# A change to a kernel

A Trainium2 kernel in raw Bass. Each change is traced through the code before it is run; then its result is given, and at the end why.

## The inputs

From the reference program:

~~~python
kernel_name = 'mk_flamingo_gated_d1_seqx_r8_94e512'
~~~

The reference program's inputs, by name, type and shape:

~~~text
x: float32 [16, 128, 128]
ctx_768: float32 [16, 120, 96]
g_xattn: float32 [1]
g_ffn: float32 [1]
L0_xattn_ln1_g: float32 [128]
L0_xattn_ln1_b: float32 [128]
L0_xattn_ln2_g: float32 [96]
L0_xattn_ln2_b: float32 [96]
L0_xattn_Wq: float32 [128, 128]
L0_xattn_bq: float32 [128]
L0_xattn_Wk: float32 [96, 128]
L0_xattn_bk: float32 [128]
L0_xattn_Wv: float32 [96, 128]
L0_xattn_bv: float32 [128]
L0_xattn_Wo: float32 [128, 128]
L0_xattn_bo: float32 [128]
L0_ffn_wqkv: float32 [2, 128, 1536]
L0_ffn_q_scale: float32 [2, 64]
L0_ffn_k_scale: float32 [2, 64]
L0_ffn_wo: float32 [2, 512, 128]
L0_ffn_ln_g: float32 [2, 128]
L0_ffn_ln_b: float32 [2, 128]
L0_ffn_w1: float32 [2, 128, 682]
L0_ffn_b1: float32 [2, 682]
L0_ffn_w2: float32 [2, 341, 128]
L0_ffn_b2: float32 [2, 128]
~~~

## The kernel

This version passes the check below. Parts that the changes do not touch are left out, as marked.

~~~python
from contextlib import ExitStack
import numpy as np
import concourse.bass as bass
from concourse import mybir
F32 = mybir.dt.float32
F32R = mybir.dt.float32r
ALU = mybir.AluOpType
ACT = mybir.ActivationFunctionType
AX = mybir.AxisListType
B, N, D = 16, 128, 128
NC, DC = 120, 96
HEADS, DH, W = 8, 64, 64
INNER = HEADS * DH
PAIRS = HEADS // 2
DEPTH = 2
HID = int(D * 4 * 2 / 3)
CH = [(0, 128), (128, 128), (256, HID - 256)]
GB = 4
NG = B // GB
EPS = 1e-5
# ... lines 21 to 23 left out
def tables():
    half = np.arange(0, DH, 2, dtype=np.float32)
    inv = (np.float32(1.0) / np.power(np.float32(10000.0), half / np.float32(DH))).astype(np.float32)
    t = np.arange(N, dtype=np.float32)
# ... lines 28 to 30 left out
    power = ((t - N // 2) / np.float32(W // 2)).astype(np.float32)
# ... lines 32 to 38 left out
    i = np.arange(N)[:, None]
    j = np.arange(N)[None, :]
    mask = np.where((j <= i) & (j >= i - W), 0.0, FAR).astype(np.float32)
    return rot, mask, np.eye(128, dtype=np.float32)
def build(nc, x, ctx_768, pack, small, tabs, wqkv, wo, w1, w2, out):
    ctx = ExitStack()
    with ctx:
        def sb(name, shape, dt=F32):
            return ctx.enter_context(nc.sbuf_tensor(name, shape, dt))
        def sem(name):
            return ctx.enter_context(nc.semaphore(name))
        def sem2(name):
            return [sem(name + "0"), sem(name + "1")]
# ... lines 52 to 54 left out
        class Carve:
            def __init__(self):
                self.at = 0
            def __call__(self, parts, *shape):
                size = int(np.prod(shape))
                v = shared[0:parts, self.at:self.at + size]
# ... lines 61 to 64 left out
        tb = sb("tb", [128, 4 * DH + N + DEPTH * 2 * DH])
        sm = sb("sm", [128, 3 * DEPTH + 6 * DEPTH])
        idn, wqT, wkT, wvT, wo_s, bo_b = (pk_[:, a:a + m] for a, m in ((0, 128), (128, 128), (256, DC + 1), (353, DC), (449, 128), (577, 128)))
# ... lines 68 to 70 left out
        msk = tb[:, 4 * DH:4 * DH + N]
        qks = tb[:, 4 * DH + N:].rearrange("p (l s d) -> p l s d", l=DEPTH, s=2)
        lgb = sm[:, 0:3 * DEPTH].rearrange("p (k l) -> p k l", k=3)
        b1_raw = sm[:, 3 * DEPTH:].rearrange("p (l c) -> p l c", l=DEPTH)
        ones = sb("ones", [128, 128])
        cen = sb("cen", [128, 128])
        epst = sb("epst", [128, 1])
        mark_v, mark_g = sb("mark_v", [128, 8]), sb("mark_g", [128, 1])
        backt = sb("backt", [128, 1])
        eps2t = sb("eps2t", [128, 1])
        tg = sb("tg", [128, 2])
        m_raw, m_s = sb("m_raw", [D, DC + 1]), sb("m_s", [D, DC + 1])
        wvo, bvm, bob, ub = sb("wvo", [DC, D]), sb("bvm", [128, 128]), sb("bob", [128, D]), sb("ub", [DC + 1, 1])
        wqkv_raw = sb("wqkv_raw", [D, DEPTH, 3 * INNER])
        wo_raw = sb("wo_raw", [128, DEPTH, PAIRS, D])
        w1_raw = sb("w1_raw", [D, DEPTH, 2 * HID])
        w2_raw = sb("w2_raw", [128, DEPTH, 3, D])
        b1_all = sb("b1_all", [128, DEPTH, 6])
        ctab = sb("ctab", [128, DEPTH, 2, DH])
        stab = sb("stab", [128, DEPTH, 2, DH])
        w1g = sb("w1g", [D, DEPTH, 2 * HID])
        xt = sb("xt", [N, B, D])
        ct = sb("ct", [NC, B, DC])
        xs = sb("xs", [D, B, N + 1])
# ... lines 95 to 107 stand in the diff
        nmb = sb("nmb", [128, GB])
        xsum = sb("xsum", [128, GB])
        xri = sb("xri", [128, GB])
        xrt = sb("xrt", [128, GB])
        sqr = sb2("sqr", [N, 2 * INNER])
        ss, ssc, lns, rr = (sb2(n, [N, 2 * HEADS]) for n in ("ss", "ssc", "lns", "rr"))
        cs, sn = sb2("cs", [N, 2 * INNER]), sb2("sn", [N, 2 * INNER])
        rT = sb2("rT", [128, 2 * PAIRS, N])
        vv = sb2("vv", [N, INNER])
# ... lines 117 to 119 left out
        oT = sb2("oT", [128, PAIRS, N])
        dsq, lnl, rstd = (sb(n, [D, GB * N]) for n in ("dsq", "lnl", "rstd"))
        gl = sb("gl", [128, 3, 512])
        uu = sb("uu", [128, 3, 512])
        cut = Carve()
        stg = [cut(D, GB, N) for _ in range(NG)]
        ot = [cut(N, GB, D) for _ in range(NG)]
        ps = ctx.enter_context(nc.psum_tensor("ps", [128, 8, 512], F32))
        QB, KB, FB, TQ, TK, SA, SB, OB = range(8)
        HA, HG = (TQ, QB, TQ), (TK, KB, TK)
        Y = slice(0, N)
# ... lines 131 to 148 stand in the diff
            sem(n) for n in ("sqq_done", "sqk_done", "sq_sum", "ss_ready", "ln_done", "r_ready"))
        tq_done, tk_done, aq_done, ak_done, mk_done = (sem(n) for n in ("tq_done", "tk_done", "aq_done", "ak_done", "mk_done"))
        rT_ps, lo_ready, hi_ready, v_ready = (sem(n) for n in ("rT_ps", "lo_ready", "hi_ready", "v_ready"))
        s_ps = sem("s_ps")
        pt_ps = sem("pt_ps")
        nm_done, p_done, ri_ready, pn_ready, pt_ready = (
            sem2(n) for n in ("nm_done", "p_done", "ri_ready", "pn_ready", "pt_ready"))
        o_ps, oT_ready, y_ps, x_upd = (sem(n) for n in ("o_ps", "oT_ready", "y_ps", "x_upd"))
        dev_ps, d2_ready, dv_out, var_ps, lnl_done, rstd_ready, hn_ready = (
            sem(n) for n in ("dev_ps", "d2_ready", "dv_out", "var_ps", "lnl_done", "rstd_ready", "hn_ready"))
        cen_ok = sem("cen_ok")
        g_ps, gl_ready, u_ready, f_acc = (
            [sem(f"{n}{c}") for c in range(3)] for n in ("g_ps", "gl_ready", "u_ready", "f_acc"))
        f_upd = sem("f_upd")
        st_T, ot_ready = sem("st_T"), sem("ot_ready")
        stored = sem("stored")
        ITEMS = DEPTH * B
        GROUPS = ITEMS // GB
        class Item:
            def __init__(self, i):
                self.i = i
                self.layer, self.b = divmod(i, B)
                self.j = i % 2
        def pipeline(step, first, end, before={}):
            for n in range(first, end):
                before.get(n, lambda: None)()
                step(n, lambda d: Item(n + d), lambda d: 0 <= n + d < ITEMS)
# ... lines 176 to 178 left out
        def x_at(n, early):
            g, left = divmod(n + early, GB)
            return g if left == 0 and 0 <= g < NG else None
# ... lines 182 to 186 left out
        def halves(t, b, nb):
            return t[0:64, bass.ds(b, nb), 0:N], t[64:128, bass.ds(b, nb), 1:N + 1]
        @block.sync
        def _(sp):
            sp.dma_start(xt[:, 0:GB, :], x[:, 0:GB, :]).then_inc(ld_x[0], 16)
            sp.dma_start(ct[:, 0:GB, :], ctx_768[:, 0:GB, :]).then_inc(ld_c[0], 16)
            sp.dma_start(xt[:, GB:2 * GB, :], x[:, GB:2 * GB, :]).then_inc(ld_x[1], 16)
            sp.dma_start(ct[:, GB:2 * GB, :], ctx_768[:, GB:2 * GB, :]).then_inc(ld_c[1], 16)
            sp.dma_start(xt[:, 2 * GB:, :], x[:, 2 * GB:, :]).then_inc(ld_x[2], 16)
            sp.dma_start(ct[:, 2 * GB:, :], ctx_768[:, 2 * GB:, :]).then_inc(ld_c[2], 16)
            sp.dma_start(wqkv_raw[:, 0, :], wqkv[:, 0, :]).then_inc(ld_wqkv[0], 16)
            sp.dma_start(wqkv_raw[:, 1, :], wqkv[:, 1, :]).then_inc(ld_wqkv[1], 16)
            for g in range(NG):
                sp.wait_ge(ot_ready, g + 1)
                sp.dma_start(out[:, g * GB:(g + 1) * GB, :], ot[g][:]).then_inc(stored, 16)
            sp.wait_ge(stored, 16 * NG)
        @block.gpsimd
        def _(pool):
            pool.dma_start(tb[:], tabs).then_inc(ld_tabs, 16)
            T = nc.gpsimd.tensor_tensor
            pool.wait_ge(ld_tabs, 16)
            for l in range(DEPTH):
                T(ctab[:, l, :, :], rott[:, 0:2, :], qks[:, l, :, :], ALU.mult).then_inc(tab_done, 1)
# ... lines 210 to 224 stand in the diff
                T(bob[:], bob[:], tg[:, 0:1].to_broadcast([128, D]), ALU.mult).then_inc(bob_ready, 1)
                pool.wait_ge(bob_ready, 1)
            def add_bias(g):
                pool.wait_ge(x_zx, GB * g + GB)
                xg = xt[:, g * GB:(g + 1) * GB, :]
                T(xg, xg, bob[:].unsqueeze(1).to_broadcast([128, GB, D]), ALU.add).then_inc(x_b, 1)
            def normalise(m, a):
                pool.wait_ge(ri_ready[a], m.i + 1)
                T(pp[m.j][:, a, :, :], pp[m.j][:, a, :, :],
                  pri[m.j][:, a * 4:a * 4 + 4].unsqueeze(2).to_broadcast([128, PAIRS, 128]), ALU.mult).then_inc(pn_ready[a], 1)
            def rotate(m, s):
                part = slice(s * INNER, (s + 1) * INNER)
                pool.wait_ge((tq_done, tk_done)[s], m.i + 1)
                T(cs[m.j][:, part], cs[m.j][:, part], sn[m.j][:, part], ALU.add).then_inc((aq_done, ak_done)[s], 1)
            def unit_k(m):
# ... lines 240 to 242 left out
                T(k, k, rr[m.j][:, HEADS:2 * HEADS].unsqueeze(2).to_broadcast([128, HEADS, DH]), ALU.mult).then_inc(mk_done, 1)
            def clamped(m):
                pool.wait_ge(sq_sum, m.i + 1)
                nc.gpsimd.tensor_scalar(ssc[m.j][:], ss[m.j][:], 1e-24, None, ALU.max).then_inc(ss_ready, 1)
            def normed_h(G):
                pool.wait_ge(rstd_ready, G + 1)
                h = hn[:, G % NG * GB:(G % NG + 1) * GB, :].rearrange("p b n -> p (b n)")
                T(h, h, rstd[:], ALU.mult).then_inc(hn_ready, 1)
# ... lines 251 to 260 stand in the diff
                    clamped(at(3))
                if on(0):
                    normalise(at(0), 1)
                    normalise(at(0), 0)
# ... lines 265 to 271 stand in the diff
            pe.wait_ge(ld_pack, 16)
            mm(ps[:, SA, 0:DC + 1], wqT, wkT, start=True, stop=True).then_inc(m_ps, 1)
            mm(ps[0:DC, SB, 0:D], wvT, wo_s, start=True, stop=True).then_inc(wvo_ps, 1)
            pe.wait_ge(bvm_ready, 1)
            mm(ps[:, TQ, 0:D], bvm[:], wo_s, start=True, stop=True).then_inc(bvo_ps, 1)
            pe.wait_ge(m_ready, 1)
            mm(ps[0:DC + 1, TK, 0:1], m_raw[:], col["b1"], start=True, stop=False)
            mm(ps[0:DC + 1, TK, 0:1], wkT, col["bq"], start=False, stop=True).then_inc(ub_ps, 1)
            def qkv(m, part, bank):
                mm(ps[:, bank, :], xs[:, m.b, 0:N], wqkv_raw[:, m.layer, part * INNER:(part + 1) * INNER],
                   start=True, stop=True).then_inc((q_ps, k_ps, v_ps)[part], 1)
            def project_q(m, n):
                if m.b % GB == 0 and m.layer == 0:
                    pe.wait_ge(x_out, 2 * (m.b // GB) + 2)
# ... lines 286 to 298 left out
            def project_v(m, n):
                pe.wait_ge(lo_ready, min(m.i + 2, ITEMS))
# ... lines 301 to 305 left out
            evacuated = {"tokens_T": (x_x1, 1), "context_T": (x_c1, 1), "queries": (x_u, 1), "values": (x_v, 1),
                         "scores": (x_p, GB), "probs_T": (x_pT, 1), "mixed": (x_res, GB), "out_T": (x_out, 2)}
            before = {
# ... lines 309 to 319 left out
            def bank_free(stage, g):
                if (stage, g) in before:
                    user, h = before[stage, g]
                    done, times = evacuated[user]
                    pe.wait_ge(done, times * (h + 1))
            def own(g):
                return OB if g < 2 else FB
            def tokens_T(g):
# ... lines 328 to 340 stand in the diff
                if g == 0:
                    pe.wait_ge(set_out, 4)
                bank_free("queries", g)
                mm(ps[0:DC + 1, own(g), :], m_s[:], zxT[:], start=True, stop=True).then_inc(x_u_ps, 1)
            def values(g):
                pe.wait_ge(x_c1, g + 1)
                bank_free("values", g)
                for i in range(GB):
                    last = mm(ps[0:NC, FB, i * D:(i + 1) * D], c1T[0:DC, i, :], wvo[:], start=True, stop=True)
                last.then_inc(x_v_ps, 1)
            def x_scores(g):
# ... lines 352 to 354 left out
                for i in range(GB):
                    last = mm(ps[:, own(g), i * NC:(i + 1) * NC], uT[:, i, :], c1T[:, i, :], start=True, stop=True)
                last.then_inc(x_s, 1)
            def probs_T(g):
                pe.wait_ge(x_p, GB * g + GB)
                bank_free("probs_T", g)
                for i in range(GB):
                    last = tr(ps[0:NC, FB, i * N:(i + 1) * N], xp[:, i, :], idn)
                last.then_inc(x_pT_ps, 1)
            def mixed(g):
                pe.wait_ge(x_pT, g + 1)
                pe.wait_ge(x_v, g + 1)
                bank_free("mixed", g)
                for i in range(GB):
                    last = mm(ps[:, own(g), i * D:(i + 1) * D], xpT[:, i, :], xv[:, i, :], start=True, stop=True)
                last.then_inc(x_y_ps, 1)
            def out_T(g):
                pe.wait_ge(x_z2, GB * g + GB)
                bank_free("out_T", g)
                if g == NG - 1:
                    pe.wait_ge(lnl_done, 1)
                for i in range(GB):
# ... lines 377 to 393 stand in the diff
                hg = hn[:, g * GB:(g + 1) * GB, :].rearrange("p b n -> p (b n)")
                if c == 0:
                    pe.wait_ge(hn_ready, G + 1)
                    pe.wait_ge(layer_w1, layer + 1)
                    pe.wait_ge(lo_ready, min(n + 4, ITEMS))
                    pe.wait_ge(hi_ready, min(n + 4, ITEMS))
                    pe.wait_ge(v_ready, min(n + 2, ITEMS))
                elif c == 1:
                    pe.wait_ge(tq_done, min(n + 6, ITEMS))
                    pe.wait_ge(tk_done, min(n + 5, ITEMS))
# ... lines 404 to 409 left out
                mm(ps[0:m, HA[c], :], w1g[:, layer, o:o + m], hg, start=True, stop=True)
                mm(ps[0:m, HG[c], :], w1g[:, layer, HID + o:HID + o + m], hg, start=True, stop=True).then_inc(g_ps[c], 1)
            def back(G, c):
                o, m = CH[c]
                pe.wait_ge(u_ready[c], G + 1)
                if c == 0 and G == 0:
                    pe.wait_ge(x_out, 2 * NG)
                if c == 0 and G > NG:
                    pe.wait_ge(ot_ready, G - NG)
                mm(ps[:, FB, :], w2_raw[0:m, G // NG, c, :], uu[0:m, c, :],
                   start=(c == 0), stop=(c == 2)).then_inc(f_acc[c], 1)
            def row_tiles(t, bank, done):
                for c in range(2 * PAIRS):
                    for u, r in enumerate((slice(0, 64), slice(64, 128))):
                        last = tr(ps[:, bank + u, c * 64:c * 64 + 64], t(c)[r, :], idn[r, r])
                last.then_inc(done, 1)
# ... lines 426 to 437 left out
            def scores_(m):
                pe.wait_ge(lo_ready, m.i + 1)
                pe.wait_ge(hi_ready, m.i + 1)
                if m.i >= 2:
                    pe.wait_ge(pt_ready[0], m.i - 1)
                    pe.wait_ge(pt_ready[1], m.i - 1)
# ... lines 444 to 451 stand in the diff
                        last = mm(ps[:, SA + a, c * 128:(c + 1) * 128], rT[m.j][r, c, :], rT[m.j][r, PAIRS + c, :], start=True, stop=True)
                last.then_inc(s_ps, 1)
            def weights_T(m):
                if m.i + 1 < ITEMS:
                    pe.wait_ge(nm_done[0], m.i + 2)
# ... lines 457 to 459 left out
                    pe.wait_ge(pt_ready[1], m.i)
                pe.wait_ge(pn_ready[0], m.i + 1)
                pe.wait_ge(pn_ready[1], m.i + 1)
                row_tiles(lambda c: pp[m.j][:, c // PAIRS, c % PAIRS, :], SA, pt_ps)
            def attend(m):
# ... lines 465 to 471 stand in the diff
                for c in range(PAIRS):
                    for a in range(2):
                        h = 2 * c + a
                        last = mm(ps[a * 64:a * 64 + 64, OB, c * 128:(c + 1) * 128], vv[m.j][:, h * DH:(h + 1) * DH],
                                  pT[m.j][:, a * PAIRS + c, :], start=True, stop=True)
                last.then_inc(o_ps, 1)
            def out_proj(m):
                pe.wait_ge(oT_ready, m.i + 1)
                for c in range(PAIRS):
                    last = mm(ps[:, OB, Y], wo_raw[:, m.layer, c, :], oT[m.j][:, c, :], start=(c == 0), stop=(c == PAIRS - 1))
                last.then_inc(y_ps, 1)
            def deviation(G):
                g = G % NG
# ... lines 485 to 487 left out
                else:
                    pe.wait_ge(x_res, NG * GB)
                mm(quad(ps[:, FB, :]), cen[:], xs[:, g * GB:(g + 1) * GB, 0:N], start=True, stop=True).then_inc(dev_ps, 1)
            def variance(G):
                pe.wait_ge(dv_out, G + 1)
                mm(ps[:, FB, :], ones[:], dsq[:], start=True, stop=True).then_inc(var_ps, 1)
            def final_T(g):
                pe.wait_ge(f_upd, 2 * (NG + g) + 4)
                if g < NG - 1:
                    pe.wait_ge(lnl_done, NG + g + 2)
                for i in range(GB):
                    last = tr(ps[:, FB, i * 128:(i + 1) * 128], stg[g][:, i, :], idn)
                last.then_inc(st_T, 1)
            def step(n, at, on):
                if (g := x_at(n, 8)) is not None:
# ... lines 503 to 505 left out
                if (g := x_at(n, 13)) is not None:
# ... lines 507 to 511 left out
                if (g := x_at(n, 10)) is not None:
# ... lines 513 to 515 left out
                if (g := x_at(n, 11)) is not None:
# ... lines 517 to 525 left out
                if (g := x_at(n, 9)) is not None:
                    probs_T(g)
                if (g := x_at(n, 12)) is not None:
# ... lines 529 to 537 left out
                if (g := x_at(n, 12)) is not None:
# ... lines 539 to 541 left out
                if (g := x_at(n, 7)) is not None:
                    out_T(g)
                if (G := group_at(n, 9)) is not None and G >= NG:
                    final_T(G - NG)
                if (G := group_at(n, 6)) is not None:
                    back(G, 1)
                if on(3):
# ... lines 549 to 563 stand in the diff
            act.wait_ge(cst_v, 7)
            def squares(m, s):
                act.wait_ge((q_ps, k_ps)[s], m.i + 1)
                A(sqr[m.j][:, s * INNER:(s + 1) * INNER], ps[:, s, :], ACT.Square).then_inc((sqq_done, sqk_done)[s], 1)
            def lengths(m):
                act.wait_ge(ss_ready, m.i + 1)
                A(lns[m.j][:], ssc[m.j][:], ACT.Ln, scale=LN_SCALE).then_inc(ln_done, 1)
                act.wait_ge(ln_done, m.i + 1)
                if m.i >= 2:
                    act.wait_ge(nm_done[0], m.i - 1)
                    act.wait_ge(nm_done[1], m.i - 1)
                A(rr[m.j][:], lns[m.j][:], ACT.Exp, scale=-0.5, bias=backt[:]).then_inc(r_ready, 1)
# ... lines 576 to 588 stand in the diff
                act.wait_ge(x_xT, g + 1)
                if g > 0:
                    act.wait_ge(x_u_ps, g)
                A(zxT[:], ps[:, own(g), :], ACT.Copy).then_inc(x_x1, 1)
            def context_affine(g):
                act.wait_ge(x_cT, g + 1)
                if g > 0:
                    act.wait_ge(x_v_ps, g)
# ... lines 597 to 602 stand in the diff
                    act.wait_ge(x_s, g)
                A(uT[:].rearrange("p b n -> p (b n)"), ps[0:DC + 1, own(g), :], ACT.Identity, bias=ub[:]).then_inc(x_u, 1)
            def exps(g):
                act.wait_ge(x_nm, 2 * g + 2)
                if g > 0:
                    act.wait_ge(x_pT_ps, g)
                    act.wait_ge(x_ri, 2 * g)
                for i in range(GB):
                    A(xp[:, i, :], ps[:, own(g), i * NC:(i + 1) * NC], ACT.Exp, bias=nmb[:, i:i + 1], scale=float(D) ** -0.5,
                      accum_out=xsum[:, i:i + 1]).then_inc(x_p, 1)
            def probs_out(g):
                act.wait_ge(x_pT_ps, g + 1)
                if g > 0:
                    act.wait_ge(x_y_ps, g)
                A(xpT[:].rearrange("p b n -> p (b n)"), ps[0:NC, FB, :], ACT.Copy).then_inc(x_pT, 1)
            def norm_out(g):
# ... lines 619 to 624 stand in the diff
                for t, q in zip(halves(xs, g * GB, GB), (0, 64)):
                    A(t, quad(ps[q:q + 64, FB, :]), ACT.Copy).then_inc(x_out, 1)
            def weights(m, a):
                act.wait_ge(nm_done[a], m.i + 1)
                for c in range(PAIRS):
                    A(pp[m.j][:, a, c, :], pp[m.j][:, a, c, :], ACT.Exp, bias=nm[m.j][:, a * 4 + c:a * 4 + c + 1],
                      scale=-1.0, accum_out=psum_[m.j][:, a * 4 + c:a * 4 + c + 1]).then_inc(p_done[a], 1)
            def weights_out(m, a):
                act.wait_ge(pt_ps, m.i + 1)
                A(pT[m.j][:, :, a * 64:a * 64 + 64], ps[:, SA + a, :].rearrange("p (c n) -> p c n", n=64), ACT.Copy).then_inc(pt_ready[a], 1)
            def heads_out(m):
                act.wait_ge(o_ps, m.i + 1)
                A(oT[m.j][:].rearrange("p c n -> p (c n)"), ps[:, OB, :], ACT.Copy).then_inc(oT_ready, 1)
            def rows_out(m, u):
                act.wait_ge(rT_ps, m.i + 1)
                A(rT[m.j][:, :, u * 64:u * 64 + 64], ps[:, TQ + u, :].rearrange("p (c n) -> p c n", n=64),
                  ACT.Copy).then_inc((lo_ready, hi_ready)[u], 1)
            def dev_square(G):
                act.wait_ge(dev_ps, G + 1)
                A(dsq[:], ps[:, FB, :], ACT.Square).then_inc(d2_ready, 1)
            def dev_rstd(G):
                act.wait_ge(var_ps, G + 1)
                A(lnl[:], ps[:, FB, :], ACT.Ln, bias=epst[:]).then_inc(lnl_done, 1)
# ... lines 648 to 650 left out
                A(rstd[:], lnl[:], ACT.Exp, scale=-0.5).then_inc(rstd_ready, 1)
            def chunk(G, c):
# ... lines 653 to 656 left out
                A(gl[0:m, c, :], ps[0:m, HG[c], :], ACT.Gelu, bias=b1_all[0:m, G // NG, 3 + c:4 + c]).then_inc(gl_ready[c], 1)
            def step(n, at, on):
# ... lines 659 to 664 left out
                if (g := x_at(n, 8)) is not None:
# ... lines 666 to 669 left out
                if (g := x_at(n, 11)) is not None:
# ... lines 671 to 675 left out
                if (g := x_at(n, 6)) is not None:
                    results(g)
                if (g := x_at(n, 7)) is not None:
                    norm_out(g)
                if (G := group_at(n, 5)) is not None:
# ... lines 681 to 687 stand in the diff
                    rows_out(at(3), 1)
                if (g := x_at(n, 13)) is not None:
                    tokens_out(g)
                if on(0):
                    heads_out(at(0))
# ... lines 693 to 703 left out
                if (g := x_at(n, 10)) is not None:
                    exps(g)
            pipeline(step, -15, ITEMS + 4)
        @block.vector
        def _(dve):
            V = nc.vector
            V.memset(ones[:], 1.0 / D).then_inc(cst_v, 1)
            V.memset(epst[:], EPS).then_inc(cst_v, 1)
# ... lines 712 to 714 left out
            V.memset(eps2t[:], EPS * EPS).then_inc(cst_v, 1)
            V.memset(c1T[DC:DC + 1, :, :], 1.0).then_inc(cst_v, 1)
            V.memset(lnxc[:], 0.0).then_inc(cst_v, 1)
            def row(t, b):
                return t[:, bass.ds(b, 1), :].rearrange("p o d -> p (o d)")
            def stats_x(g):
                dve.wait_ge(ld_x[min(g, 2)], 16)
# ... lines 722 to 740 stand in the diff
                dve.wait_ge(m_ps, 1)
                V.tensor_copy(m_raw[:], ps[:, SA, 0:DC + 1]).then_inc(m_ready, 1)
                V.tensor_scalar(m_s[:], ps[:, SA, 0:DC + 1], col["g1"], None, ALU.mult).then_inc(set_out, 1)
                dve.wait_ge(wvo_ps, 1)
                V.tensor_copy(wvo[:], ps[0:DC, SB, 0:D]).then_inc(set_out, 1)
                V.tensor_tensor(cen[:], idn, ones[:], ALU.subtract).then_inc(set_out, 1)
                dve.wait_ge(bvo_ps, 1)
                V.tensor_tensor(bob[:], ps[:, TQ, 0:D], bo_b, ALU.add).then_inc(bob_sum, 1)
# ... lines 749 to 776 stand in the diff
                    dve.wait_ge(x_p, GB * g)
                V.tensor_reduce(nmx[:], ps[:, own(g), 0:GB * NC].rearrange("p (b n) -> p b n", b=GB), AX.X, ALU.max).then_inc(x_nm, 1)
                dve.wait_ge(x_nm, 2 * g + 1)
                V.tensor_scalar(nmb[:], nmx[:], -float(D) ** -0.5, None, ALU.mult).then_inc(x_nm, 1)
            def sums(g):
# ... lines 782 to 784 left out
                V.tensor_scalar(xrt[:], xri[:], tg[:, 0:1], None, ALU.mult).then_inc(x_ri, 1)
            def residual(g):
                dve.wait_ge(x_ri, 2 * g + 2)
                dve.wait_ge(x_b, g + 1)
                dve.wait_ge(x_y_ps, g + 1)
                for i in range(GB):
                    V.scalar_tensor_tensor(out=row(xt, g * GB + i), in0=ps[:, own(g), i * D:(i + 1) * D], scalar=xrt[:, i:i + 1],
                                           in1=row(xt, g * GB + i), op0=ALU.mult, op1=ALU.add).then_inc(x_res, 1)
            def stats_out(g):
                apart(V, x_res, GB * g + GB, 3)
# ... lines 795 to 809 stand in the diff
            def turns(m, s):
                dve.wait_ge((sqq_done, sqk_done)[s], m.i + 1)
                if m.i >= 2:
                    dve.wait_ge(rT_ps, m.i - 1)
                part = slice(s * INNER, (s + 1) * INNER)
                V.tensor_tensor(heads(cs[m.j], s), ps[:, QB + s, :].rearrange("p (h d) -> p h d", d=DH),
                                ctab[:, m.layer, s, :].unsqueeze(1).to_broadcast([128, HEADS, DH]), ALU.mult)
                turned = ps[:, QB + s, :].rearrange("p (h u e) -> p h u e", u=2, e=32)[:, :, ::-1, :]
                V.tensor_tensor(sn[m.j][:, part].rearrange("p (h u e) -> p h u e", u=2, e=32), turned,
                                stab[:, m.layer, s, :].rearrange("p (u e) -> p u e", u=2).unsqueeze(1).to_broadcast([128, HEADS, 2, 32]),
                                ALU.mult).then_inc((tq_done, tk_done)[s], 1)
# ... lines 821 to 824 left out
            def maxima_(m, a):
                dve.wait_ge(r_ready, m.i + 1)
                apart(V, s_ps, m.i + 1, a)
                for c in range(PAIRS):
                    h = 2 * c + a
                    last = V.tensor_tensor_reduce(out=pp[m.j][:, a, c, :], in0=ps[:, SA + a, c * 128:(c + 1) * 128], in1=msk[:],
                                                  scale=rr[m.j][:, h:h + 1], scalar=3e38, op0=ALU.add, op1=ALU.min,
                                                  accum_out=nm[m.j][:, a * 4 + c:a * 4 + c + 1])
                last.then_inc(nm_done[a], 1)
# ... lines 834 to 839 left out
            def attn_residual(m):
                dve.wait_ge(y_ps, m.i + 1)
                for t, q in zip(halves(xs, m.b, 1), (0, 64)):
                    t = t.rearrange("p o n -> p (o n)")
                    V.tensor_tensor(t, ps[q:q + 64, OB, Y], t, ALU.add).then_inc(x_upd, 1)
            def dev_out(G):
                g = G % NG
                dve.wait_ge(d2_ready, G + 1)
                V.tensor_copy(hn[:, g * GB:(g + 1) * GB, :].rearrange("p b n -> p (b n)"), ps[:, FB, :]).then_inc(dv_out, 1)
            def gate(G, c):
# ... lines 850 to 853 left out
                V.scalar_tensor_tensor(out=uu[0:m, c, :], in0=ps[0:m, HA[c], :], scalar=b1_all[0:m, G // NG, c:c + 1],
                                       in1=gl[0:m, c, :], op0=ALU.add, op1=ALU.mult).then_inc(u_ready[c], 1)
            def update(G):
                layer, g = divmod(G, NG)
                dve.wait_ge(f_acc[2], G + 1)
                for t, q in zip(halves(xs, g * GB, GB), (0, 64)):
                    V.scalar_tensor_tensor(out=t if layer + 1 < DEPTH else stg[g][q:q + 64, :, :],
                                           in0=quad(ps[q:q + 64, FB, :]), scalar=lgb[q:q + 64, 2, layer:layer + 1], in1=t,
                                           op0=ALU.add, op1=ALU.add).then_inc(f_upd, 1)
            def result(g):
                dve.wait_ge(st_T, g + 1)
                V.scalar_tensor_tensor(out=ot[g][:].rearrange("p b n -> p (b n)"), in0=ps[:, FB, :], scalar=tg[:, 1:2],
# ... lines 866 to 883 stand in the diff
                    inverse(at(2), 1)
                if (G := group_at(n, 6)) is not None:
                    gate(G, 0)
                    gate(G, 1)
                    gate(G, 2)
                if (g := x_at(n, 9)) is not None:
# ... lines 890 to 892 left out
                if on(5):
                    squared(at(5))
                if on(3):
                    maxima_(at(3), 1)
                if on(2):
# ... lines 898 to 905 stand in the diff
                    maxima(g)
                if on(5):
# ... lines 908 to 918 stand in the diff
    rot, mask, ident = tables()
    f, x_ = "L0_ffn_", "L0_xattn_"
    def column(v):
        return np.pad(v, (0, 128 - v.shape[0]))[:, None]
    def rows(v):
        return np.broadcast_to(v[None], (128,) + v.shape).reshape(128, -1)
    pack = np.concatenate(
        [ident, a[x_ + "Wq"].T, a[x_ + "Wk"].T, a[x_ + "bk"][:, None], a[x_ + "Wv"].T, a[x_ + "Wo"], rows(a[x_ + "bo"])]
# ... lines 927 to 929 left out
    b1 = a[f + "b1"].reshape(DEPTH, 2, HID)
    small = np.concatenate([np.stack([a[f + n] for n in ("ln_g", "ln_b", "b2")]).transpose(2, 0, 1).reshape(D, -1),
                            chunks(b1).transpose(2, 0, 1, 3).reshape(128, -1)], 1)
    tabs = np.concatenate([rot.reshape(N, -1), mask, rows(np.stack([a[f + "q_scale"], a[f + "k_scale"]], 1))], 1)
    given = {
        "x": a["x"].transpose(1, 0, 2), "ctx": a["ctx_768"].transpose(1, 0, 2), "pack": pack, "small": small, "tabs": tabs,
        "wqkv": a[f + "wqkv"].transpose(1, 0, 2), "wo": a[f + "wo"].reshape(DEPTH, PAIRS, 128, D).transpose(2, 0, 1, 3),
        "w1": a[f + "w1"].transpose(1, 0, 2), "w2": chunks(a[f + "w2"].transpose(0, 2, 1)).transpose(2, 0, 3, 1)}
    return {n: np.ascontiguousarray(v, dtype=np.float32) for n, v in given.items()}
def kernel(**inputs):
# ... lines 940 to 946 left out
    args.append(nc.dram_tensor("out_0_dram", (N, B, D), F32, kind="ExternalOutput").ap())
# ... lines 948 to 950 left out
~~~

## The check

Each version is built for the chip and then run in the instruction-level simulator with its race detector on. The run must end, and the outputs must be finite and agree with the reference within bounds. A version can fail by a data race, a semaphore race, a deadlock, NaN or inf, wrong values, a read of memory that it has not written, or a refusal by the build. The simulator fills memory that was never written with NaN and refuses most reads of bytes that still belong to an earlier tile.

## Change 1, to the kernel above

~~~diff
--- before.py
+++ after.py
@@ -95,13 +95,12 @@
         hn = sb("hn", [D, B, N])
         bst = sb("bst", [128, GB, 6])
         cst = sb("cst", [128, GB, 6])
-        mv, cmv = sb("mv", [128, GB, 2]), sb("cmv", [128, GB, 2])
-        lnxc, rxc = sb("lnxc", [128, 2 * GB]), sb("rxc", [128, 2 * GB])
-        mr = sb("mr", [128, GB])
+        mv, cmv = sb("mv", [128, NG, GB, 2]), sb("cmv", [128, NG, GB, 2])
+        lnxc, rxc = sb("lnxc", [128, NG, 2 * GB]), sb("rxc", [128, NG, 2 * GB])
         bst2, mv2 = sb("bst2", [128, GB, 6]), sb("mv2", [128, GB, 2])
         lnv2, r2 = sb("lnv2", [128, GB]), sb("r2", [128, GB])
         cut = Carve()
-        zx, zc = cut(N, GB, D), cut(NC, GB, DC)
+        zx = [cut(N, GB, D) for _ in range(2)]
         zxT, c1T, uT = cut(D, GB * N), cut(DC + 1, GB, NC), cut(DC + 1, GB, N)
         xv, xp, xpT, zo = cut(NC, GB, D), cut(N, GB, NC), cut(NC, GB, N), cut(N, GB, D)
         nmx = sb("nmx", [128, GB])
@@ -131,18 +130,19 @@
         block = ctx.enter_context(nc.Block())
         ld_x, ld_c = ([sem(f"{n}{k}") for k in range(3)] for n in ("ld_x", "ld_c"))
         ld_wqkv = sem2("ld_wqkv")
-        ld_pack, ld_small, ld_tabs, ld_w = (sem(n) for n in ("ld_pack", "ld_small", "ld_tabs", "ld_w"))
+        ld_pack, ld_small, ld_tabs, ld_w1, ld_wo, ld_w2 = (
+            sem(n) for n in ("ld_pack", "ld_small", "ld_tabs", "ld_w1", "ld_wo", "ld_w2"))
         cst_v, tanh_done, tab_done = sem("cst_v"), sem("tanh_done"), sem("tab_done")
         bvm_ready, m_ps, wvo_ps, bvo_ps, ub_ps, m_ready, set_out, bob_sum, bob_ready = (
             sem(n) for n in ("bvm_ready", "mix_ps", "wvo_ps", "bvo_ps", "ub_ps", "m_ready", "set_out", "bob_sum", "bob_ready"))
         b1_ps, b1_done = sem("b1_ps"), sem("b1_done")
-        x_sx, x_mx, x_sc, x_mc, x_ln, x_rs, x_mr, x_zx, x_zc, x_b = (
-            sem(n) for n in ("x_sx", "x_mx", "x_sc", "x_mc", "x_ln", "x_rs", "x_mr", "x_zx", "x_zc", "x_b"))
+        x_sx, x_mx, x_sc, x_mc, x_ln, x_rs, x_cx, x_cc, x_zx, x_zc, x_b = (
+            sem(n) for n in ("x_sx", "x_mx", "x_sc", "x_mc", "x_ln", "x_rs", "x_cx", "x_cc", "x_zx", "x_zc", "x_b"))
         x_xT, x_cT, x_x1, x_c1, x_u_ps, x_u, x_v_ps, x_v = (
             sem(n) for n in ("x_xT", "x_cT", "x_x1", "x_c1", "x_u_ps", "x_u", "x_v_ps", "x_v"))
         x_s, x_nm, x_p, x_ri, x_pT_ps, x_pT, x_y_ps = (
             sem(n) for n in ("x_s", "x_nm", "x_p", "x_ri", "x_pT_ps", "x_pT", "x_y_ps"))
-        x_res, x_st2, x_rs2, x_z2, x_T2, x_out = (sem(n) for n in ("x_res", "x_st2", "x_rs2", "x_z2", "x_T2", "x_out"))
+        x_res, x_st2, x_rs2, x_c2, x_z2, x_T2, x_out = (sem(n) for n in ("x_res", "x_st2", "x_rs2", "x_c2", "x_z2", "x_T2", "x_out"))
         layer_w1 = sem("layer_w1")
         q_ps, k_ps, v_ps = (sem(n) for n in ("q_ps", "k_ps", "v_ps"))
         sqq_done, sqk_done, sq_sum, ss_ready, ln_done, r_ready = (
@@ -210,15 +210,36 @@
                 for u in range(2):
                     T(stab[:, l, :, u * 32:u * 32 + 32], rott[:, 2:4, u * 32:u * 32 + 32],
                       qks[:, l, :, (1 - u) * 32:(1 - u) * 32 + 32], ALU.mult).then_inc(tab_done, 1)
+            def wide(t, parts, n):
+                return t.unsqueeze(2).to_broadcast([parts, GB, n])
             def context_in(g):
-                r = rxc[0:NC, GB:2 * GB]
+                c = ct[:, g * GB:(g + 1) * GB, :]
+                pool.wait_ge(x_mc, GB * g + GB)
+                T(c, c, wide(cmv[0:NC, g, :, 0], NC, DC), ALU.subtract).then_inc(x_cc, 1)
+                pool.wait_ge(x_cc, g + 1)
                 pool.wait_ge(x_rs, g + 1)
-                if g > 0:
-                    pool.wait_ge(x_cT, g)
-                T(mr[0:NC, :], cmv[0:NC, :, 0], r, ALU.mult).then_inc(x_mr, 1)
-                T(zc[:], ct[:, g * GB:(g + 1) * GB, :], r.unsqueeze(2).to_broadcast([NC, GB, DC]), ALU.mult).then_inc(x_mr, 1)
-                pool.wait_ge(x_mr, 2 * g + 2)
-                T(zc[:], zc[:], mr[0:NC, :].unsqueeze(2).to_broadcast([NC, GB, DC]), ALU.subtract).then_inc(x_zc, 1)
+                T(c, c, wide(rxc[0:NC, g, GB:2 * GB], NC, DC), ALU.mult).then_inc(x_zc, 1)
+            def normed(g):
+                z = zx[g % 2]
+                pool.wait_ge(x_mx, GB * g + GB)
+                if g > 1:
+                    pool.wait_ge(x_xT, g - 1)
+                T(z[:], xt[:, g * GB:(g + 1) * GB, :], wide(mv[:, g, :, 0], N, D), ALU.subtract).then_inc(x_cx, 1)
+                pool.wait_ge(x_cx, g)
+                pool.wait_ge(x_rs, g + 1)
+                T(z[:], z[:], wide(rxc[:, g, 0:GB], N, D), ALU.mult).then_inc(x_zx, GB)
+            def stack_in(g):
+                pool.wait_ge(x_st2, 2 * GB * g + 2 * GB)
+                pool.wait_ge(x_T2, g)
+                T(zo[:], xt[:, g * GB:(g + 1) * GB, :], wide(mv2[:, :, 0], N, D), ALU.subtract).then_inc(x_c2, 1)
+                pool.wait_ge(x_c2, g)
+                pool.wait_ge(x_rs2, 2 * g + 2)
+                T(zo[:], zo[:], wide(r2[:], N, D), ALU.mult).then_inc(x_z2, GB)
+            def scaled_w1():
+                pool.wait_ge(ld_w1, 16)
+                pool.wait_ge(ld_small, 16)
+                for l in range(DEPTH):
+                    T(w1g[:, l, :], w1_raw[:, l, :], lgb[:, 0, l:l + 1].to_broadcast([D, 2 * HID]), ALU.mult).then_inc(layer_w1, 1)
             def bias_gated():
                 pool.wait_ge(tanh_done, 1)
                 pool.wait_ge(bob_sum, 1)
@@ -251,10 +272,20 @@
             def step(n, at, on):
                 if on(2):
                     unit_k(at(2))
-                if (g := x_at(n, 11)) is not None:
-                    context_in(g)
+                if n == -11:
+                    context_in(0)
+                    context_in(1)
+                    normed(1)
+                if n == -9:
+                    bias_gated()
                 if (g := x_at(n, 8)) is not None:
                     add_bias(g)
+                if n == -8:
+                    context_in(2)
+                    normed(2)
+                    context_in(3)
+                    normed(3)
+                    scaled_w1()
                 if (G := group_at(n, 7)) is not None:
                     normed_h(G)
                 if on(3):
@@ -265,7 +296,9 @@
                 if on(3):
                     rotate(at(3), 0)
                     rotate(at(3), 1)
-            pipeline(step, -11, ITEMS + 4, before={-9: bias_gated})
+                if (g := x_at(n, 7)) is not None and g > 0:
+                    stack_in(g)
+            pipeline(step, -11, ITEMS + 4)
         @block.tensor
         def _(pe):
             mm, tr = nc.tensor.matmul, nc.tensor.transpose
@@ -328,13 +361,13 @@
                 pe.wait_ge(x_zx, GB * g + GB)
                 bank_free("tokens_T", g)
                 for i in range(GB):
-                    last = tr(ps[:, own(g), i * N:(i + 1) * N], zx[:, i, :], idn)
+                    last = tr(ps[:, own(g), i * N:(i + 1) * N], zx[g % 2][:, i, :], idn)
                 last.then_inc(x_xT, 1)
             def context_T(g):
                 pe.wait_ge(x_zc, g + 1)
                 bank_free("context_T", g)
                 for i in range(GB):
-                    last = tr(ps[0:DC, FB, i * NC:(i + 1) * NC], zc[:, i, :], idn[0:NC, 0:NC])
+                    last = tr(ps[0:DC, FB, i * NC:(i + 1) * NC], ct[:, g * GB + i, :], idn[0:NC, 0:NC])
                 last.then_inc(x_cT, 1)
             def queries(g):
                 pe.wait_ge(x_x1, g + 1)
@@ -377,17 +410,24 @@
                     last = tr(ps[:, FB, i * N:(i + 1) * N], zo[:, i, :], idn)
                 last.then_inc(x_T2, 1)
             def bias_products():
-                pe.wait_ge(ld_w, 16 * 3)
+                pe.wait_ge(ld_w1, 16)
                 pe.wait_ge(ld_small, 16)
-                pe.wait_ge(set_out, 4)
-                pe.wait_ge(bob_sum, 1)
+                pe.wait_ge(x_res, 2 * GB)
                 for l in range(DEPTH):
                     for s in range(2):
                         for c, (o, m) in enumerate(CH):
                             k = l * 6 + s * 3 + c
-                            last = mm(ps[0:m, SA, k:k + 1], w1_raw[:, l, s * HID + o:s * HID + o + m], lgb[:, 1, l:l + 1],
+                            last = mm(ps[0:m, OB, k:k + 1], w1_raw[:, l, s * HID + o:s * HID + o + m], lgb[:, 1, l:l + 1],
                                       start=True, stop=True)
                 last.then_inc(b1_ps, 1)
+            def constants_out():
+                pe.wait_ge(set_out, 4)
+                pe.wait_ge(bob_sum, 1)
+                pe.wait_ge(ld_wqkv[0], 16)
+            def last_weights():
+                bias_products()
+                pe.wait_ge(ld_wo, 16)
+                pe.wait_ge(ld_w2, 16)
             def hidden(G, c, n):
                 o, m = CH[c]
                 layer, g = divmod(G, NG)
@@ -444,8 +484,6 @@
                 elif m.i > 0:
                     pe.wait_ge(nm_done[0], m.i)
                     pe.wait_ge(nm_done[1], m.i)
-                else:
-                    pe.wait_ge(b1_done, 3)
                 for c in range(PAIRS):
                     for a in range(2):
                         r = slice(a * 64, a * 64 + 64)
@@ -465,7 +503,7 @@
                 if m.i > 0:
                     pe.wait_ge(x_upd, 2 * m.i)
                 else:
-                    pe.wait_ge(x_res, 2 * GB)
+                    pe.wait_ge(b1_done, 3)
                 pe.wait_ge(v_ready, m.i + 1)
                 pe.wait_ge(pt_ready[0], m.i + 1)
                 pe.wait_ge(pt_ready[1], m.i + 1)
@@ -549,15 +587,15 @@
                     scores_(at(3))
                 if on(4):
                     rows_T(at(4), n)
-            pipeline(step, -13, ITEMS + 6, before={-6: bias_products, -5: lambda: pe.wait_ge(ld_wqkv[0], 16), B - 5: lambda: pe.wait_ge(ld_wqkv[1], 16)})
+            pipeline(step, -13, ITEMS + 6, before={-5: constants_out, -1: last_weights, B - 5: lambda: pe.wait_ge(ld_wqkv[1], 16)})
         @block.scalar
         def _(act):
             A = nc.scalar.activation
             act.dma_start(pk_[:], pack).then_inc(ld_pack, 16)
             act.dma_start(sm[:], small).then_inc(ld_small, 16)
-            act.dma_start(w1_raw[:], w1).then_inc(ld_w, 16)
-            act.dma_start(wo_raw[:], wo).then_inc(ld_w, 16)
-            act.dma_start(w2_raw[:], w2).then_inc(ld_w, 16)
+            act.dma_start(w1_raw[:], w1).then_inc(ld_w1, 16)
+            act.dma_start(wo_raw[:], wo).then_inc(ld_wo, 16)
+            act.dma_start(w2_raw[:], w2).then_inc(ld_w2, 16)
             act.wait_ge(ld_pack, 16)
             A(tg[:], gates, ACT.Tanh).then_inc(tanh_done, 1)
             nc.scalar.preload_act_table_set("natural_log_exp_and_others")
@@ -576,13 +614,10 @@
             def norms(g):
                 act.wait_ge(x_mx, GB * g + GB)
                 act.wait_ge(x_mc, GB * g + GB)
-                A(lnxc[:, 0:GB], mv[:, :, 1], ACT.Ln, bias=eps2t[:], scale=1.0 + EPS).then_inc(x_ln, 1)
-                A(lnxc[0:NC, GB:2 * GB], cmv[0:NC, :, 1], ACT.Ln, bias=epst[0:NC, :]).then_inc(x_ln, 1)
+                A(lnxc[:, g, 0:GB], mv[:, g, :, 1], ACT.Ln, bias=eps2t[:], scale=1.0 + EPS).then_inc(x_ln, 1)
+                A(lnxc[0:NC, g, GB:2 * GB], cmv[0:NC, g, :, 1], ACT.Ln, bias=epst[0:NC, :]).then_inc(x_ln, 1)
                 act.wait_ge(x_ln, 2 * g + 2)
-                if g > 0:
-                    act.wait_ge(x_zx, GB * g)
-                    act.wait_ge(x_zc, g)
-                A(rxc[:], lnxc[:], ACT.Exp, scale=-0.5).then_inc(x_rs, 1)
+                A(rxc[:, g, :], lnxc[:, g, :], ACT.Exp, scale=-0.5).then_inc(x_rs, 1)
             def own(g):
                 return OB if g < 2 else FB
             def tokens_out(g):
@@ -597,6 +632,11 @@
                     act.wait_ge(x_s, g)
                 A(c1T[0:DC, :, :].rearrange("p b n -> p (b n)"), ps[0:DC, FB, 0:GB * NC], ACT.Identity,
                   scale=col["g2"][0:DC, :], bias=col["b2"][0:DC, :]).then_inc(x_c1, 1)
+            def values_out(g):
+                act.wait_ge(x_v_ps, g + 1)
+                if g > 0:
+                    act.wait_ge(x_y_ps, g)
+                A(xv[:].rearrange("p b d -> p (b d)"), ps[0:NC, FB, :], ACT.Copy).then_inc(x_v, 1)
             def queries_out(g):
                 act.wait_ge(x_u_ps, g + 1)
                 if g > 0:
@@ -619,6 +659,8 @@
                 act.wait_ge(x_st2, 2 * GB * g + 2 * GB)
                 A(lnv2[:], mv2[:, :, 1], ACT.Ln, bias=epst[:]).then_inc(x_rs2, 1)
                 act.wait_ge(x_rs2, 2 * g + 1)
+                if g > 0:
+                    act.wait_ge(x_z2, GB * g)
                 A(r2[:], lnv2[:], ACT.Exp, scale=-0.5).then_inc(x_rs2, 1)
             def results(g):
                 act.wait_ge(x_T2, g + 1)
@@ -681,7 +723,8 @@
                     dev_rstd(G)
                 if (g := x_at(n, 11)) is not None:
                     queries_out(g)
-                if (g := x_at(n, 15)) is not None:
+                    values_out(g)
+                if (g := {-15: 0, -11: 1, -10: 2, -7: 3}.get(n)) is not None:
                     norms(g)
                 if on(3):
                     rows_out(at(3), 0)
@@ -722,19 +765,15 @@
                 for i in range(GB):
                     V.bn_stats(bst[:, i, :], row(xt, g * GB + i)).then_inc(x_sx, 1)
                 apart(V, x_sx, GB * g + GB, 2)
-                if g > 0:
-                    dve.wait_ge(x_rs, g)
-                for i in range(GB):
-                    V.bn_aggr(mv[:, i, :], bst[:, i, :]).then_inc(x_mx, 1)
+                for i in range(GB):
+                    V.bn_aggr(mv[:, g, i, :], bst[:, i, :]).then_inc(x_mx, 1)
             def stats_c(g):
                 dve.wait_ge(ld_c[min(g, 2)], 16)
                 for i in range(GB):
                     V.bn_stats(cst[0:NC, i, :], row(ct, g * GB + i)).then_inc(x_sc, 1)
                 apart(V, x_sc, GB * g + GB, 5)
-                if g > 0:
-                    dve.wait_ge(x_zc, g)
-                for i in range(GB):
-                    V.bn_aggr(cmv[0:NC, i, :], cst[0:NC, i, :]).then_inc(x_mc, 1)
+                for i in range(GB):
+                    V.bn_aggr(cmv[0:NC, g, i, :], cst[0:NC, i, :]).then_inc(x_mc, 1)
             def constants():
                 dve.wait_ge(ld_pack, 16)
                 V.tensor_copy(bvm[:], col["bv"].to_broadcast([128, 128])).then_inc(bvm_ready, 1)
@@ -749,28 +788,17 @@
                 dve.wait_ge(ub_ps, 1)
                 V.tensor_copy(ub[:], ps[0:DC + 1, TK, 0:1]).then_inc(set_out, 1)
             def ffn_constants():
-                dve.wait_ge(ld_w, 16 * 3)
-                dve.wait_ge(ld_small, 16)
-                for l in range(DEPTH):
-                    V.tensor_scalar(w1g[:, l, :], w1_raw[:, l, :], lgb[:, 0, l:l + 1], None, ALU.mult).then_inc(layer_w1, 1)
                 dve.wait_ge(b1_ps, 1)
                 for c, (o, m) in enumerate(CH):
-                    V.tensor_tensor(b1_all[0:m, :, c::3], ps[0:m, SA, 0:12].rearrange("p (l s c) -> p l s c", l=2, s=2)[:, :, :, c],
+                    V.tensor_tensor(b1_all[0:m, :, c::3], ps[0:m, OB, 0:12].rearrange("p (l s c) -> p l s c", l=2, s=2)[:, :, :, c],
                                     b1_raw[0:m, :, c::3], ALU.add).then_inc(b1_done, 1)
             def own(g):
                 return OB if g < 2 else FB
-            def normed(g):
-                dve.wait_ge(x_rs, g + 1)
-                if g > 0:
-                    dve.wait_ge(x_xT, g)
-                for i in range(GB):
-                    V.tensor_scalar(zx[:, i, :], row(xt, g * GB + i), mv[:, i, 0:1], rxc[:, i:i + 1],
+            def first_normed():
+                dve.wait_ge(x_rs, 1)
+                for i in range(GB):
+                    V.tensor_scalar(zx[0][:, i, :], row(xt, i), mv[:, 0, i, 0:1], rxc[:, 0, i:i + 1],
                                     ALU.subtract, ALU.mult).then_inc(x_zx, 1)
-            def values_out(g):
-                dve.wait_ge(x_v_ps, g + 1)
-                if g > 0:
-                    dve.wait_ge(x_y_ps, g)
-                V.tensor_copy(xv[:].rearrange("p b d -> p (b d)"), ps[0:NC, FB, :]).then_inc(x_v, 1)
             def maxima(g):
                 dve.wait_ge(x_s, g + 1)
                 if g > 0:
@@ -795,15 +823,15 @@
                 for i in range(GB):
                     V.bn_stats(bst2[:, i, :], row(xt, g * GB + i)).then_inc(x_st2, 1)
                 apart(V, x_st2, 2 * GB * g + GB, 4)
+                if g > 0:
+                    dve.wait_ge(x_z2, GB * g)
                 for i in range(GB):
                     V.bn_aggr(mv2[:, i, :], bst2[:, i, :]).then_inc(x_st2, 1)
-            def stack_in(g):
-                dve.wait_ge(x_st2, 2 * GB * g + 2 * GB)
-                dve.wait_ge(x_rs2, 2 * g + 2)
-                if g > 0:
-                    dve.wait_ge(x_T2, g)
-                for i in range(GB):
-                    V.tensor_scalar(zo[:, i, :], row(xt, g * GB + i), mv2[:, i, 0:1], r2[:, i:i + 1],
+            def first_stack_in():
+                dve.wait_ge(x_st2, 2 * GB)
+                dve.wait_ge(x_rs2, 2)
+                for i in range(GB):
+                    V.tensor_scalar(zo[:, i, :], row(xt, i), mv2[:, i, 0:1], r2[:, i:i + 1],
                                     ALU.subtract, ALU.mult).then_inc(x_z2, 1)
             def heads(t, s):
                 return t[:, s * INNER:(s + 1) * INNER].rearrange("p (h d) -> p h d", d=DH)
@@ -866,18 +894,17 @@
                                        in1=xt[:, g * GB:(g + 1) * GB, :].rearrange("p b n -> p (b n)"),
                                        op0=ALU.mult, op1=ALU.add).then_inc(ot_ready, 1)
             def step(n, at, on):
-                if (g := x_at(n, 11)) is not None:
-                    values_out(g)
                 if on(5):
                     turns(at(5), 0)
                 if (g := x_at(n, 8)) is not None:
                     stats_out(g)
                 if (G := group_at(n, 10)) is not None and G >= NG:
                     result(G - NG)
-                if (g := x_at(n, 14)) is not None:
-                    normed(g)
-                if (g := x_at(n, 18)) is not None:
+                if n == -14:
+                    first_normed()
+                if (g := {-18: 0, -14: 1, -12: 2, -10: 3}.get(n)) is not None:
                     stats_c(g)
+                    stats_x(g)
                 if on(0):
                     attn_residual(at(0))
                 if on(2):
@@ -898,8 +925,6 @@
                     inverse(at(2), 0)
                 if (g := x_at(n, 9)) is not None:
                     residual(g)
-                if (g := x_at(n, 18)) is not None:
-                    stats_x(g)
                 if on(3):
                     maxima_(at(3), 0)
                 if (g := x_at(n, 11)) is not None:
@@ -908,11 +933,11 @@
                     turns(at(5), 1)
                 if (G := group_at(n, 6)) is not None:
                     update(G)
-                if (g := x_at(n, 8)) is not None:
-                    stack_in(g)
+                if n == -8:
+                    first_stack_in()
                 if (G := group_at(n, 3)) is not None:
                     dev_out(G)
-            pipeline(step, -18, ITEMS + 7, before={-16: constants, -5: lambda: dve.wait_ge(tab_done, 6), -3: ffn_constants})
+            pipeline(step, -18, ITEMS + 7, before={-16: constants, -5: lambda: dve.wait_ge(tab_done, 6), 0: ffn_constants})
 PACK = 713
 def laid_out(inputs):
     a = {n: np.asarray(v) for n, v in inputs.items()}
~~~

### Trace

1. Hunks in order.
 - `mv`, `cmv`, `lnxc`, `rxc` gain an `NG` axis; `mr` and `zc` go; `zx` becomes two buffers.
 - Semaphores: `ld_w` splits into `ld_w1`, `ld_wo`, `ld_w2`; `x_mr` becomes `x_cx`, `x_cc`; `x_c2` is new.
 - Pool: `context_in` works in place on `ct`; `normed`, `stack_in`, `scaled_w1` arrive; the schedule changes.
 - PE: `zx[g % 2]`, `ct` as transpose source, bias products from bank SA to OB, `constants_out`, `last_weights`, changed first waits in `scores_` and `attend`.
 - Act: split load semaphores, `norms` per group, `values_out` arrives, `norm_out` gains a wait.
 - DVE: `first_normed`, `first_stack_in`, earlier statistics, smaller `ffn_constants` at n=0.

2. Carve. Old elements per partition: 512+384+512+480+512+512+480+512+512 = 4416. New: 1024+512+480+512+512+480+512+512 = 4544. The second carve takes 8*512 = 4096. The width of `shared` is in left-out lines, so no overflow can be shown. The later `stg`/`ot` reuse occurs in layer 1, after the gated part.

3. Statistics. `stats_c`/`stats_x` run at n=-18, -14, -12, -10 for g=0..3, so `x_mx` and `x_mc` reach 4, 8, 12, 16. Each group owns its `mv`, `cmv`, `lnxc`, `rxc` slice, so the removed overwrite waits guarded bytes that are no longer reused. `rxc[:, g, :]` reads context rows 120..127 that the Ln does not write. `V.memset(lnxc[:], 0.0)` supplies them, and `act.wait_ge(cst_v, 7)` precedes.

4. `context_in(g)`. It waits `x_mc` 4g+4, so every read of that `ct` group by the statistics is finished. Subtract raises `x_cc` to g+1, waited on; then `x_rs` g+1; then multiply raises `x_zc`. Calls come 0, 1, 2, 3, so the counts match. The operands `[120,4,96]` with a broadcast `[120,4]` are all SBUF, legal for GpSimd. PE waits `x_zc` g+1 before reading `ct`.

5. `normed` counts. It runs for g=1,2,3 only: after the first subtract `x_cx` is 1, and the wait is `x_cx >= g` = 1. Later 2 and 3. Correct. Reuse: g=2 rewrites `zx[0]` after `x_xT >= 1`; g=3 rewrites `zx[1]` after `x_xT >= 2`.

6. Could `x_zx >= 4` for tokens_T(0) be met by Pool's `.then_inc(x_zx, GB)` for g=1 rather than DVE's four? Pool's increment needs `x_rs >= 2`, from `norms(1)`, which needs `x_mx >= 8`. In DVE step n=-14 `first_normed()` comes before `stats_x(1)`. The Trainium skill calls the Vector queue strict FIFO and says the next operation does not start until the pipe empties. So the four DVE increments precede Pool's. The same question for `x_z2`: Pool's g=1 waits `x_T2 >= 1`, which follows `out_T(0)` and its `x_z2 >= 4`. Both are ordered.

7. Increment by 4 on a compute instruction. The Trainium skill's summary says compute semaphores go by 1, but names no refusal of a larger step. This is a residual build risk, not a shown fault.

8. `stack_in`, g=1,2,3 at Pool n=-3, 1, 5. `x_c2` counts 1, 2, 3 against waits of g. It waits `x_st2` 8g+8, `x_T2` g and `x_rs2` 2g+2. Overwriting `mv2` waits `x_z2 >= 4g` in `stats_out`; overwriting `r2` waits the same in `norm_out`. For g=1 those are met by `first_stack_in` (4), for g=2 by Pool g=1 (8), for g=3 by 12. No stale buffer remains.

9. Startup cycle? Pool n=-11 needs `x_mc` 8 and `x_rs` 2. Act does `norms(1)` at n=-11 after `queries_out(0)` and `values_out(0)`. Those need PE work on group 0, which needs `x_zc` 1, given by `context_in(0)`, whose `x_rs` 1 came at n=-15. Pool then reaches `add_bias(0)` at n=-8 before `context_in(2)`. DVE's `residual(0)` waits `x_b` 1, available. `context_in(3)` needs `x_rs` 4 from Act n=-7, after `norm_out(0)` and values_out(1); those need `x_st2` 8, `x_zc` 2 and `x_zx` 8, all given earlier by Pool. No circle in the printed lines.

10. `values_out` on Act. For g>=2 `own(g)` is FB, shared with the values. Act calls `queries_out(g)` before `values_out(g)`; a PE order of values first on FB would lock it. PE's call order and the `before` map are mostly left out, so this cannot be decided. The `xv` overwrite waits `x_y_ps >= g`, as the DVE form did.

11. Later circle? At n=5 Pool needs `x_st2` 32 from DVE n=4, which needs `x_z2` 12 from Pool n=1. Act's `norm_out(3)` at n=5 needs the same 12. `out_T(3)` on PE comes after. At n=1 Pool's earlier calls concern items 1, 3 and 4, whose DVE parts are at n=-1. It advances.

12. Bias products in OB. OB serves groups 0 and 1 only, and `pe.wait_ge(x_res, 2 * GB)` = 8 says `residual(1)` has read it. `ffn_constants` waits `b1_ps` and reads OB; the next OB writer, `attend(0)`, waits `b1_done` 3. DVE issues that before its step n=0, without needing PE's n=0 work, so no lock. The `ld_small` wait removed from DVE is covered through `b1_ps`, since PE waited it.

13. `scores_(0)` lost its wait. SA was last read by DVE for `m_raw` and `m_s`; `constants_out` waits `set_out` 4 at n=-5, before n=-3. TQ is covered by `bob_sum`, TK by the fourth `set_out`. That closes the bank question.

14. Weights. `scaled_w1` waits `ld_w1` and `ld_small`; `hidden` waits `layer_w1`. `wo_raw` and `w2_raw` are waited for in `last_weights` at n=-1, before `out_proj(0)` and `back`. `b1_all` is written before `attend(0)` passes, hence before any `hidden` result reaches `chunk` or `gate`.

15. Arithmetic is unchanged: (x-mean)*r replaces x*r-mean*r for the context. The riskiest new access is the shared `x_zx` count and the two `zx` buffers, closed by `pool.wait_ge(x_rs, g + 1)` and `pool.wait_ge(x_xT, g - 1)`. What remains is the unseen width of `shared`, the unseen PE order and the increment of 4. No printed line leads to a failure, so a pass is expected.

Verdict before the run: it passes the check (chance of passing: 77 in 100).

### Result

The version passed the check.

## Why change 1 passed

A near version deadlocked:

~~~text
DeadlockException: Deadlock detected!
simulate(): machine quiescent with 14 timeline(s) still parked — deadlock:
  Core 0: ACT waits for PL, PL waits for ACT.
  Core 0: ACT is stuck at I-3645 (Activation, kernel.py:608): ss_ready (Sem168) is 0 and must be >= 1. PL I-135 (TensorScalarPtr, kernel.py:267) would add 1, but comes 2 instructions after I-132, where PL is stuck; 31 more instructions would add to it.
  Core 0: PL is stuck at I-132 (EventSemaphore, just before kernel.py:237): x_rs2 (Sem156) is 2 and must be >= 4. ACT I-3655 (Activation, kernel.py:660) would add 1, but comes 5 instructions after I-3645, where ACT is stuck; 5 more instructions would add to it.
[cut]
~~~

From that version to this one:

~~~diff
--- before.py
+++ after.py
@@ -287,6 +287,4 @@
                     normed(3)
                     scaled_w1()
-                if (g := x_at(n, 7)) is not None and g > 0:
-                    stack_in(g)
                 if (G := group_at(n, 7)) is not None:
                     normed_h(G)
@@ -299,4 +297,6 @@
                     rotate(at(3), 0)
                     rotate(at(3), 1)
+                if (g := x_at(n, 7)) is not None and g > 0:
+                    stack_in(g)
             pipeline(step, -11, ITEMS + 4)
         @block.tensor
~~~

The weakest place is Pool's step at n=-3, the first trip of `stack_in` (g=1). It waits for `x_rs2` at 2g+2 = 4, and both missing increments come from Act's `norm_out(1)`.

In the near version `stack_in(g)` stood before `normed_h` and `clamped(at(3))`. Pool parked with `x_rs2` "2 and must be >= 4". Act was parked earlier in its own order, in the `ACT.Ln` of `lengths`, with `ss_ready` at 0. Only Pool's `clamped(at(3))`, item 0 at n=-3, would raise that, and it came two instructions after Pool's wait. Act's next `x_rs2` increment came five instructions after its own.

Here `stack_in(g)` is the last call of Pool's step. `clamped` raises `ss_ready` first, Act passes `lengths` and reaches `norm_out(1)`, and `x_rs2` gets to 4. The rule comes from the code and the message: each engine here stops at its first unmet wait, so the increment the other engine needs must come before that wait. The remaining counts agree: `x_cx`, `x_c2`, `x_z2` and `x_T2` each match the calls that raise them.

On a chip. No chip run of this version is shown, and a pass in the simulator leaves that open.

The trace in hindsight. Steps 9 and 11 support the pass on deadlock, but neither walks Pool n=-3, where the near version stopped. Step 11 is false in "items 1, 3 and 4, whose DVE parts are at n=-1": item 3's `turns` run at n=-2. It also leaves out Act's `lengths` and Pool's `clamped`, the wait and the increment on one side of the near version's circle. Step 9 is false in "all given earlier by Pool": `x_st2` is raised by DVE's `stats_out`, and the first four of `x_zx` by DVE's `first_normed`. Step 6 drops a warning of the Trainium skill: a next Vector operation that is not held starts earlier; the order it concludes is not refuted. Step 15 names the `x_zx` count and `zx` buffers as riskiest and passes over the place of `stack_in`. Step 10, and step 14's `hidden` order, rested on left-out lines. The result settles, for the checker, the increment of 4, the width of `shared` and the PE order.

To carry over. When work moves to another in-order engine, walk its first trip and list which increments later in that step the engine it waits for needs first; the place of the call within the step can decide between a pass and a deadlock.
